# A change to a kernel

A Trainium2 kernel in Tile. Each change is traced through the code before it is run; then its result is given, and at the end why.

## The inputs

From the reference program:

~~~python
kernel_name = 'mk_seq_postln_d1_jaxref_r2_db3043'
_drawn_inputs = setup_inputs
def setup_inputs(seed: int=0):
    np.random.seed(seed)
    _w = jnp.asarray
    def _L0_attn_setup():
        import jax, jax.numpy as jnp
        import numpy as np
        import math
        D_MODEL = 512
        NHEAD = 16
        M = 128
        D_K = D_MODEL // NHEAD
        EPS = 1e-06
        def create_orf(key, d_k, m):
            k1, k2 = jax.random.split(key)
            n_blocks = math.ceil(m / d_k)
            blocks = jax.random.normal(k1, (n_blocks, d_k, d_k), dtype=jnp.float32)
            q, _ = jnp.linalg.qr(blocks)
            scale = jnp.linalg.norm(jax.random.normal(k2, (m, d_k), dtype=jnp.float32), axis=1)
            return scale[:, None] * q.reshape(-1, d_k)[:m]
        def feature_map(x, orf):
            m, d_k = orf.shape
            proj = x @ orf.T / d_k ** 0.25
            norm = jnp.sum(x * x, axis=-1, keepdims=True) / (2.0 * math.sqrt(d_k))
            return (jnp.exp(proj - norm) + EPS) / math.sqrt(m)
        key = jax.random.key(seed)
        ks = jax.random.split(key, 10)
        s = 1.0 / math.sqrt(D_MODEL)
        inp = {'x': jax.random.normal(ks[0], (4, 2048, D_MODEL), dtype=jnp.float32)}
        names = ['q', 'k', 'v', 'o']
        for i, n in enumerate(names):
            inp[f'W{n}'] = jax.random.uniform(ks[1 + 2 * i], (D_MODEL, D_MODEL), dtype=jnp.float32, minval=-s, maxval=s)
            inp[f'b{n}'] = jax.random.uniform(ks[2 + 2 * i], (D_MODEL,), dtype=jnp.float32, minval=-s, maxval=s)
        inp['orf'] = create_orf(ks[9], D_K, M)
        return inp
    _L0_attn_in = _L0_attn_setup()
    def _L0_ffn_setup():
        import jax, jax.numpy as jnp
        import numpy as np
        EPS = 1e-05
        @jax.custom_vjp
        def ste_quantize(w):
            scale = jnp.maximum(jnp.mean(jnp.abs(w)), EPS)
            return jnp.clip(jnp.round(w / scale), -1.0, 1.0)
        def _ste_fwd(w):
            return (ste_quantize(w), None)
        def _ste_bwd(_, g):
            return (g,)
        ste_quantize.defvjp(_ste_fwd, _ste_bwd)
        key = jax.random.key(seed)
        k1, k2 = jax.random.split(key)
        x = jax.random.normal(k1, (8, 4096, 512), dtype=jnp.float32)
        weight = jax.random.normal(k2, (512, 512), dtype=jnp.float32) * 0.02
        return {'x': x, 'weight': weight}
    _L0_ffn_in = _L0_ffn_setup()
    _d = {'L0_attn_x': _L0_attn_in['x'], 'L0_attn_Wq': _L0_attn_in['Wq'], 'L0_attn_bq': _L0_attn_in['bq'], 'L0_attn_Wk': _L0_attn_in['Wk'], 'L0_attn_bk': _L0_attn_in['bk'], 'L0_attn_Wv': _L0_attn_in['Wv'], 'L0_attn_bv': _L0_attn_in['bv'], 'L0_attn_Wo': _L0_attn_in['Wo'], 'L0_attn_bo': _L0_attn_in['bo'], 'L0_attn_orf': _L0_attn_in['orf'], 'L0_ffn_weight': _L0_ffn_in['weight']}
    _x0 = _d['L0_attn_x']
    _d['L0_attn_x'] = jax.random.normal(jax.random.fold_in(jax.random.key(seed), 1), (8, 1024, 512), dtype=_x0.dtype)
    del _x0
    return _d
def setup_inputs(seed=0):
    import zlib
    import numpy as np
    out = dict(_drawn_inputs(seed))
    spreads = {}
    factors = {}
    for name, (base, spread) in spreads.items():
        noise = np.random.default_rng([zlib.crc32(name.encode()), seed]).standard_normal(out[name].shape)
        drawn = base * np.exp(spread * noise) if base else spread * noise
        out[name] = jnp.asarray(drawn.astype(out[name].dtype))
    for name, factor in factors.items():
        out[name] = (out[name] * factor).astype(out[name].dtype)
    return out
~~~

## The kernel

This version passes the check below.

~~~python
import bisect
import math
from contextlib import ExitStack
import concourse.bass as bass
import concourse.tile as tile
from concourse import mybir
from concourse._compat import with_exitstack
from concourse.masks import make_identity
F32 = mybir.dt.float32
F16 = mybir.dt.float16
AF = mybir.ActivationFunctionType
ALU = mybir.AluOpType
AX = mybir.AxisListType
PSUM = bass.MemoryType.PSUM
DRAM = bass.MemoryType.DRAM
P = 128
NB, L, D = 8, 1024, 512
NTOK = NB * L
H, DK, M = 16, 32, 128
TB = 512
NBLK = NTOK // TB
BPB = L // TB
NTT = TB // P
KT = D // P
HPT = P // DK
EPS_F = 1e-6
EPS_LN = 1e-5
EPS_Q = 1e-5
ORF_SCALE = float(DK) ** -0.25
NEG_NORM = -1.0 / (2.0 * math.sqrt(DK))
QK_SCALE = 2.0**8
QK_MAX = 2.0**15
NORM_SCALE = NEG_NORM / QK_SCALE**2
ORF_UP = 2.0**7
NORM_ROW = QK_SCALE * ORF_UP
NORM_LOW = 2.0**10
EXP_SCALE = 1.0 / NORM_ROW
X1_SCALE = 2.0**8
NF = 3 * DK + 2
SPLITTER = 2.0**23 + 1.0
TINY = 1e-30
XBUFS = 8
YBUFS = 5
EBUFS = 10
STAGING = {"k": "rb", "v": "esum", "q": "rb", "o": "xraw"}
class Order:
    def __init__(self):
        self.tensor, self.others = [], []
    def pe(self, place, length, fn, *args):
        step = {"place": place, "length": length, "fn": fn, "args": args, "n": len(self.tensor)}
        self.tensor.append(step)
        return step
    def gen(self, places, length, gen):
        places = list(places)
        for n, place in enumerate(places):
            if n == len(places) - 1:
                step = self.pe(place, length, lambda: [None for _ in gen])
            else:
                self.pe(place, length, lambda: next(gen, None))
        return step
    def at(self, place, fn, *args):
        self.others.append((None, place, len(self.others), fn, args))
    def after(self, step, delay, fn, *args):
        self.others.append((step, delay, len(self.others), fn, args))
    def emit(self):
        steps = sorted(self.tensor, key=lambda s: (s["place"], s["n"]))
        now, places, times = -1e9, [], []
        for s in steps:
            s["start"] = max(now, s["place"])
            s["end"] = now = s["start"] + s["length"]
            places.append(s["place"])
            times.append(s["start"])
        out = [(s["start"], 0, s["n"], s["fn"], s["args"]) for s in steps]
        for step, d, n, fn, args in self.others:
            if step is None:
                k = bisect.bisect_right(places, d) - 1
                time = d if k < 0 else max(d, times[k])
            else:
                time = step["end"] + d
            out.append((time, 1, n, fn, args))
        for _, _, _, fn, args in sorted(out, key=lambda s: s[:3]):
            fn(*args)
@with_exitstack
def tile_postln_layer(
    ctx: ExitStack,
    tc: tile.TileContext,
    x: bass.AP,
    xT: bass.AP,
    wqT: bass.AP,
    wkT: bass.AP,
    wvT: bass.AP,
    woT: bass.AP,
    bqT: bass.AP,
    bkT: bass.AP,
    bv: bass.AP,
    bo: bass.AP,
    orfT3: bass.AP,
    wfT: bass.AP,
    rows: bass.AP,
    pick: bass.AP,
    out: bass.AP,
):
    nc = tc.nc
    const = ctx.enter_context(tc.tile_pool(name="const", bufs=1))
    sb = ctx.enter_context(tc.tile_pool(name="sb", bufs=2))
    dram = ctx.enter_context(tc.tile_pool(name="dram", bufs=16, space=DRAM))
    pj = ctx.enter_context(tc.tile_pool(name="pj", bufs=6, space=PSUM))
    pacc = ctx.enter_context(tc.tile_pool(name="pacc", bufs=1, space=PSUM))
    def ctile(shape, dt, name):
        return const.tile(shape, dt, tag=name, name=name)
    def half(name):
        return sb.tile([P, TB], F32, tag="half", name=name, bufs=11)
    def block(tag, name):
        return sb.tile([P, KT, TB], F32, tag=tag, name=name, bufs=1)
    def small(shape, name, bufs=4):
        return sb.tile(shape, F32, tag="s" + "_".join(str(n) for n in [*shape, bufs]), name=name, bufs=bufs)
    ident = ctile([P, P], F32, "ident")
    make_identity(nc, ident)
    ones = ctile([P, P], F32, "ones")
    nc.gpsimd.memset(ones, 1.0)
    order = Order()
    class Largest:
        def __init__(self, name):
            self.name, self.parts = name, None
        def piece(self, kt, raw):
            if self.parts is None:
                self.parts = small([P, KT], f"amax_{self.name}", 8)
            nc.vector.tensor_reduce(self.parts[:, kt : kt + 1], raw, AX.X, ALU.max, apply_absolute_value=True)
        def whole(self, raw):
            self.parts = small([P, KT], f"amax_{self.name}", 8)
            nc.vector.tensor_reduce(self.parts, raw, AX.X, ALU.max, apply_absolute_value=True)
        def close(self):
            self.col = small([P, 1], f"acol_{self.name}", 24)
            nc.vector.tensor_reduce(self.col, self.parts, AX.X, ALU.max)
        def turn(self):
            ps = pj.tile([P, P], F32, tag="pj", name=f"amt_{self.name}")
            nc.tensor.matmul(ps[0:1, :], self.col, ident, start=True, stop=True)
            self.turned = ps
        def across(self):
            self.row = small([P, 1], f"arow_{self.name}", 24)
            nc.vector.tensor_reduce(self.row[0:1, :], self.turned[0:1, :], AX.X, ALU.max)
        def spread(self):
            self.all = pj.tile([P, 2], F32, tag="pj", name=f"ams_{self.name}")
            nc.tensor.matmul(self.all[:, 0:1], ones[0:1, :], self.row[0:1, :], start=True, stop=True)
        def keep(self, out):
            nc.vector.tensor_scalar_max(out, self.all[:, 0:1], TINY)
        def steps(self, place, gap=3.0):
            step = order.pe(place, 0.15, self.turn)
            order.after(step, 0.2, self.across)
            return order.pe(place + gap, 0.15, self.spread)
    def power_of_two(out, m, name):
        a = small([P, 1], f"pa_{name}", 24)
        nc.vector.tensor_scalar_mul(a, m, SPLITTER)
        b = small([P, 1], f"pb_{name}", 24)
        nc.vector.tensor_sub(b, a, m)
        nc.vector.tensor_sub(out, a, b)
    def scale_pair(up, down, m, name):
        p = small([P, 1], f"pp_{name}", 24)
        power_of_two(p, m, name)
        nc.vector.tensor_scalar_mul(down, p, 2.0**-14)
        nc.vector.reciprocal(up, down)
    xm = ctile([P, NBLK], F32, "xm")
    xup = ctile([P, NBLK], F32, "xup")
    xdown = ctile([P, NBLK], F32, "xdown")
    wm = ctile([P, 4], F32, "wm")
    wup = ctile([P, 4], F32, "wup")
    wdn = ctile([P, 4], F32, "wdn")
    vsum_w = ctile([P, 1], F32, "vsum_w")
    WHICH = {"k": 0, "v": 1, "q": 2, "o": 3}
    weights = {}
    class W:
        def __init__(self, src, which):
            self.src, self.which, self.c = src, which, slice(WHICH[which], WHICH[which] + 1)
            self.largest = Largest(f"w{which}")
        def load(self):
            self.raw = block(STAGING[self.which], f"wraw_{self.which}")
            nc.sync.dma_start(self.raw, self.src.rearrange("(k p) o -> p k o", p=P))
        def measure(self):
            self.largest.whole(self.raw)
            self.largest.close()
        def scale(self):
            c = self.c
            self.largest.keep(wm[:, c])
            scale_pair(wup[:, c], wdn[:, c], wm[:, c], f"w{self.which}")
            if self.which in "kq":
                nc.vector.tensor_scalar_mul(wdn[:, c], wdn[:, c], QK_SCALE)
        def tiles(self):
            self.h = ctile([P, KT, D], F16, f"wh_{self.which}")
            self.l = ctile([P, KT, D], F16, f"wl_{self.which}")
            weights[self.which] = self
        def high(self, kt):
            nc.scalar.activation(self.h[:, kt, :], self.raw[:, kt, :], AF.Copy, scale=wup[:, self.c])
        def low(self, kt):
            c, raw = self.c, self.raw[:, kt, :]
            nc.vector.scalar_tensor_tensor(
                self.l[:, kt, :], raw, wup[:, c], self.h[:, kt, :], op0=ALU.mult, op1=ALU.subtract
            )
        def total(self):
            ps = pj.tile([P, 2], F32, tag="pj", name=f"wtot_{self.which}")
            nc.tensor.matmul(ps[:, 0:1], ones, self.largest.col, start=True, stop=True)
            self.totals = ps
        def keep_total(self):
            nc.vector.tensor_copy(vsum_w, self.totals[:, 0:1])
    class X:
        def __init__(self, t):
            self.t, self.c = t, slice(t, t + 1)
            self.h, self.l = [], []
            self.down, self.bounds = {}, {}
            self.largest = Largest(f"x{t}")
        def load(self):
            t = self.t
            self.raw = block("xraw", f"xraw_{t}")
            nc.sync.dma_start(self.raw, xT.rearrange("(k p) n -> p k n", p=P)[:, :, t * TB : (t + 1) * TB])
        def measure(self):
            self.largest.whole(self.raw)
            self.largest.close()
        def scale(self):
            t, c = self.t, self.c
            self.largest.keep(xm[:, c])
            scale_pair(xup[:, c], xdown[:, c], xm[:, c], f"x{t}")
        def unscale(self, which):
            for w in which:
                d = small([P, 1], f"down_{w}_{self.t}", 24)
                nc.vector.tensor_mul(d, xdown[:, self.c], wdn[:, weights[w].c])
                self.down[w] = d
                if w in "kq":
                    up = small([P, 1], f"up_{w}_{self.t}", 24)
                    nc.vector.reciprocal(up, d)
                    bias = biases[w]
                    top = small([P, KT], f"top_{w}_{self.t}", 12)
                    nc.vector.tensor_scalar_mul(top, bias.top, up)
                    bottom = small([P, KT], f"bottom_{w}_{self.t}", 12)
                    nc.vector.tensor_scalar_mul(bottom, bias.bottom, up)
                    self.bounds[w] = top, bottom
        def high(self, kt):
            t, c = self.t, self.c
            xh = sb.tile([P, TB], F16, tag="xh", name=f"xh_{t}_{kt}", bufs=XBUFS)
            nc.scalar.activation(xh, self.raw[:, kt, :], AF.Copy, scale=xup[:, c])
            self.h.append(xh)
        def low(self, kt):
            t, c = self.t, self.c
            xl = sb.tile([P, TB], F16, tag="xl", name=f"xl_{t}_{kt}", bufs=XBUFS)
            nc.vector.scalar_tensor_tensor(
                xl, self.raw[:, kt, :], xup[:, c], self.h[kt], op0=ALU.mult, op1=ALU.subtract
            )
            self.l.append(xl)
    def project(w, xs, i, name):
        ps = pj.tile([P, TB], F32, tag="pj", name=name)
        c = slice(i * P, (i + 1) * P)
        n = 0
        for a, b in ((w.h, xs.h), (w.l, xs.h), (w.h, xs.l)):
            for kt in range(KT):
                nc.tensor.matmul(ps, a[:, kt, c], b[kt], start=(n == 0), stop=(n == 3 * KT - 1))
                n += 1
            if n < 3 * KT:
                yield
        return ps
    def token_product(ah, al, tt, w, name):
        c = slice(tt * P, (tt + 1) * P)
        ps = pj.tile([P, D], F32, tag="pj", name=name)
        n = 0
        for a, wt in ((ah, w.h), (ah, w.l), (al, w.h)):
            for kt in range(KT):
                nc.tensor.matmul(ps, a[kt][:, c], wt[:, kt, :], start=(n == 0), stop=(n == 3 * KT - 1))
                n += 1
            if n < 3 * KT:
                yield
        return ps
    ws = {which: W(src, which) for which, src in (("k", wkT), ("v", wvT), ("q", wqT), ("o", woT))}
    for w in ws.values():
        w.tiles()
    x0, w0 = X(0), ws["k"]
    w0.raw, x0.raw = block(STAGING["k"], "wraw_k"), block("xraw", "xraw_0")
    for kt in range(KT):
        nc.sync.dma_start(w0.raw[:, kt, :], wkT[kt * P : (kt + 1) * P, :])
        nc.scalar.dma_start(x0.raw[:, kt, :], xT[kt * P : (kt + 1) * P, 0:TB])
        w0.largest.piece(kt, w0.raw[:, kt, :])
        x0.largest.piece(kt, x0.raw[:, kt, :])
    class Bias:
        def __init__(self, src, which):
            self.b = ctile([P, KT], F32, f"b{which}_sb")
            self.top = ctile([P, KT], F32, f"b{which}_top")
            self.bottom = ctile([P, KT], F32, f"b{which}_bottom")
            nc.scalar.dma_start(self.b, src)
        def scale(self):
            nc.vector.tensor_scalar_mul(self.b, self.b, QK_SCALE)
            nc.vector.tensor_scalar(self.top, self.b, -1.0, QK_MAX, op0=ALU.mult, op1=ALU.add)
            nc.vector.tensor_scalar(self.bottom, self.b, -1.0, -QK_MAX, op0=ALU.mult, op1=ALU.add)
    bk = Bias(bkT, "k")
    bq = Bias(bqT, "q")
    biases = {"k": bk, "q": bq}
    bv_sb = ctile([P, D], F32, "bv_sb")
    nc.scalar.dma_start(bv_sb, bv.rearrange("(o d) -> o d", o=1).to_broadcast([P, D]))
    bo_sb = ctile([P, D], F32, "bo_sb")
    nc.scalar.dma_start(bo_sb, bo.rearrange("(o d) -> o d", o=1).to_broadcast([P, D]))
    row_sb = ctile([P, KT + 2], F32, "row_sb")
    nc.scalar.dma_start(row_sb, rows)
    sel = ctile([P, DK], F32, "sel")
    nc.gpsimd.memset(sel, 0.0)
    selv = sel.rearrange("p (a b) -> p a b", b=HPT)
    for j in range(HPT):
        nc.gpsimd.memset(selv[DK * j : DK * (j + 1), :, j], 1.0)
    neg_half = ctile([P, 1], F32, "neg_half")
    nc.gpsimd.memset(neg_half, -0.5)
    of = ctile([NF, M], F16, "of")
    setup = sb.tile([P, KT, M], F32, tag="rest", name="setup", bufs=2)
    o_raw, o_s, o_l, n_row = (setup[:, n, :] for n in range(4))
    feats = slice(0, 3 * DK)
    nc.scalar.dma_start(o_raw[feats], orfT3)
    def features():
        nc.vector.tensor_scalar(o_s[feats], o_raw[feats], ORF_SCALE, ORF_UP, op0=ALU.mult, op1=ALU.mult)
        nc.vector.tensor_copy(of[feats, :], o_s[feats])
        nc.vector.tensor_sub(o_l[feats], o_s[feats], of[feats, :])
        nc.vector.tensor_copy(of[2 * DK : 3 * DK, :], o_l[2 * DK : 3 * DK])
        nc.vector.memset(n_row[3 * DK : NF], NORM_ROW / NORM_LOW)
        nc.vector.memset(n_row[3 * DK : 3 * DK + 1], NORM_ROW)
        nc.vector.tensor_copy(of[3 * DK : NF, :], n_row[3 * DK : NF])
    skv_all = ctile([P, NB, KT], F32, "skv_all")
    sks_all = ctile([P, NB], F32, "sks_all")
    oup = ctile([P, NB], F32, "oup")
    odown = ctile([P, NB], F32, "odown")
    bv_max = ctile([P, 1], F32, "bv_max")
    class Ternary:
        def __init__(self):
            self.w = ctile([P, KT, D], F16, "tern")
            self.scale = ctile([P, 1], F32, "wscale")
            self.down = ctile([P, 1], F32, "wdown")
        def load(self):
            self.raw = block("rb", "wraw_f")
            nc.sync.dma_start(self.raw, wfT.rearrange("(k p) o -> p k o", p=P))
        def sums(self):
            self.sum = sb.tile([P, KT], F32, tag="wsum", name="wsum", bufs=1)
            nc.vector.tensor_reduce(self.sum, self.raw, AX.X, ALU.add, apply_absolute_value=True)
        def total(self):
            self.ps = pj.tile([P, KT], F32, tag="pj", name="tot_ps")
            nc.tensor.matmul(self.ps, ones, self.sum, start=True, stop=True)
        def scales(self):
            tot = sb.tile([P, 1], F32, tag="tot", name="tot", bufs=1)
            nc.vector.tensor_reduce(tot, self.ps, AX.X, ALU.add)
            nc.vector.tensor_scalar(self.scale, tot, 1.0 / (D * D), EPS_Q, op0=ALU.mult, op1=ALU.max)
            nc.vector.tensor_scalar_mul(self.down, self.scale, 1.0 / X1_SCALE)
            self.bounds = sb.tile([P, 2], F32, tag="hs", name="hs", bufs=1)
            nc.vector.tensor_scalar_mul(self.bounds[:, 0:1], self.scale, 0.5)
            nc.vector.tensor_scalar_mul(self.bounds[:, 1:2], self.scale, -0.5)
        def split(self, kt):
            lt = half(f"lt_{kt}")
            raw, hs = self.raw[:, kt, :], self.bounds
            nc.vector.tensor_scalar(lt, raw, hs[:, 1:2], None, op0=ALU.is_lt)
            nc.vector.scalar_tensor_tensor(self.w[:, kt, :], raw, hs[:, 0:1], lt, op0=ALU.is_gt, op1=ALU.subtract)
    tern = Ternary()
    class Stacked:
        def __init__(self, t, which, bias, xs):
            self.t, self.which, self.bias, self.xs = t, which, bias, xs
            self.ps, self.sqs, self.ds, self.st, self.part, self.rest = {}, {}, {}, {}, {}, {}
        def proj(self, i):
            self.ps[i] = yield from project(weights[self.which], self.xs, i, f"{self.which}_ps_{self.t}_{i}")
        def clamp(self, i):
            ps = self.ps[i]
            top, bottom = self.xs.bounds[self.which]
            nc.vector.tensor_scalar(ps, ps, top[:, i : i + 1], bottom[:, i : i + 1], op0=ALU.min, op1=ALU.max)
        def high(self, i):
            tag = f"{self.which}_{self.t}_{i}"
            part = sb.tile([P, 2, TB], F16, tag="part", name=f"part_{tag}", bufs=3)
            sq = sb.tile([P, TB], F32, tag="sq", name=f"sq_{tag}", bufs=4)
            b, down = self.bias.b[:, i : i + 1], self.xs.down[self.which]
            nc.scalar.activation(part[:, 1, :], self.ps[i], AF.Identity, bias=b, scale=down)
            nc.scalar.activation(sq, self.ps[i], AF.Square, bias=b, scale=down)
            self.part[i], self.sqs[i] = part, sq
        def remainder(self, i):
            self.rest[i] = sb.tile([P, TB], F32, tag="rest", name=f"rest_{self.which}_{self.t}_{i}", bufs=2)
            nc.vector.scalar_tensor_tensor(
                self.rest[i],
                self.ps[i],
                self.xs.down[self.which],
                self.part[i][:, 1, :],
                op0=ALU.mult,
                op1=ALU.subtract,
            )
        def low(self, i):
            nc.scalar.activation(
                self.part[i][:, 0, :], self.rest[i], AF.Identity, bias=self.bias.b[:, i : i + 1]
            )
        def spill(self, i, r):
            if i not in self.ds:
                self.ds[i] = dram.tile([2, DK, HPT, TB], F16, tag="ds", name=f"ds_{self.which}_{self.t}_{i}")
            nc.sync.dma_start(self.ds[i][r].rearrange("d j t -> j d t"), self.part[i][:, r, :])
        def project(self, i, places):
            step = gen(places, 0.87, self.proj(i))
            after(step, 0.3, self.clamp, i)
            after(step, 1.2, self.high, i)
            after(step, 3.0, self.remainder, i)
            after(step, 3.0, self.spill, i, 1)
            after(step, 4.2, self.low, i)
            after(step, 5.5, self.spill, i, 0)
        def norm(self):
            self.nps = pj.tile([P, TB], F32, tag="pj", name=f"n_ps_{self.which}_{self.t}")
            for i in range(KT):
                nc.tensor.matmul(self.nps[DK * i : DK * (i + 1), :], sel, self.sqs[i], start=True, stop=True)
        def norm_high(self):
            self.n2 = sb.tile([P, 2, TB], F16, tag="n", name=f"n_{self.which}_{self.t}", bufs=1)
            nc.scalar.mul(self.n2[:, 0, :], self.nps, NORM_SCALE)
        def norm_rest(self):
            self.nr = half(f"nr_{self.which}_{self.t}")
            nc.vector.scalar_tensor_tensor(
                self.nr, self.nps, NORM_SCALE, self.n2[:, 0, :], op0=ALU.mult, op1=ALU.subtract
            )
        def norm_low(self):
            nc.scalar.mul(self.n2[:, 1, :], self.nr, NORM_LOW)
        def norm_store(self):
            self.dn = dram.tile([P, 2, TB], F16, tag="dn", name=f"dn_{self.which}_{self.t}", bufs=3)
            nc.sync.dma_start(self.dn, self.n2)
        def norms(self, place):
            step = pe(place, 0.6, self.norm)
            after(step, 0.3, self.norm_high)
            after(step, 1.8, self.norm_rest)
            after(step, 3.0, self.norm_low)
            after(step, 4.0, self.norm_store)
        def stack(self, i):
            st = sb.tile([P, HPT, TB], F16, tag="st", name=f"st_{self.which}_{self.t}_{i}", bufs=5)
            ds = self.ds[i].rearrange("r d j t -> (r d) j t")
            nc.sync.dma_start(st[0 : 2 * DK], ds)
            nc.sync.dma_start(st[2 * DK : 3 * DK], ds[DK : 2 * DK])
            self.st[i] = st
        def stack_norm(self, i):
            nc.sync.dma_start(
                self.st[i][3 * DK : NF], self.dn[DK * i : DK * i + HPT].rearrange("j r t -> r j t")
            )
    class KBlock(Stacked):
        def __init__(self, t, xs):
            super().__init__(t, "k", bk, xs)
            self.b, self.half = divmod(t, BPB)
            self.vps, self.vs, self.eps, self.es = {}, {}, {}, {}
        def v(self, tt):
            self.vps[tt] = yield from token_product(
                self.xs.h, self.xs.l, tt, weights["v"], f"v_ps_{self.t}_{tt}"
            )
        def v_bias(self, tt):
            self.vs[tt] = half(f"v_{self.t}_{tt}")
            nc.vector.scalar_tensor_tensor(
                self.vs[tt], self.vps[tt], self.xs.down["v"], bv_sb, op0=ALU.mult, op1=ALU.add
            )
        def v_sum(self, tt, sums):
            vs = self.vs
            if self.half == 0 and tt == 0:
                return
            if self.half == 0 and tt == 1:
                sums["v"] = sb.tile([P, D], F32, tag="vsum", name=f"vsum_{self.b}", bufs=1)
                nc.gpsimd.tensor_tensor(sums["v"], vs[0], vs[1], op=ALU.add)
            else:
                nc.gpsimd.tensor_tensor(sums["v"], sums["v"], vs[tt], op=ALU.add)
        def values(self, tt, places, sums):
            step = gen(places, 0.87, self.v(tt))
            after(step, 0.3, self.v_bias, tt)
            after(step, 1.3, self.v_sum, tt, sums)
        def product(self, i, tt):
            c = slice(tt * P, (tt + 1) * P)
            ps = pj.tile([P, HPT, M], F32, tag="pj", name=f"kf_ps_{self.t}_{i}_{tt}")
            for j in range(HPT):
                nc.tensor.matmul(ps[:, j, :], self.st[i][0:NF, j, c], of, start=True, stop=True)
            self.eps[i, tt] = ps
        def exp(self, i, tt):
            e = sb.tile([P, HPT, M], F32, tag="e", name=f"e_{self.t}_{i}_{tt}", bufs=EBUFS)
            nc.scalar.activation(e, self.eps[i, tt], AF.Exp, scale=EXP_SCALE)
            self.es[i, tt] = e
        def e_sum(self, i, tt, sums):
            if self.half == 0 and i == 0 and tt == 1:
                sums["e"] = block("esum", f"esum_{self.b}")
            if self.half == 0 and tt == 0:
                return
            es = sums["e"][:, i, :]
            before = es
            if self.half == 0 and tt == 1:
                before = self.es[i, 0].rearrange("p j m -> p (j m)")
            nc.gpsimd.tensor_tensor(es, before, self.es[i, tt].rearrange("p j m -> p (j m)"), op=ALU.add)
        def feature(self, i, tt, place, sums):
            step = pe(place, 0.23, self.product, i, tt)
            after(step, 0.3, self.exp, i, tt)
            after(step, 1.3, self.e_sum, i, tt, sums)
        def kv(self, i, sums):
            b = self.b
            if self.half == 0 and i == 0:
                sums["kvt"] = pacc.tile([P, D], F32, tag="kvt", name=f"kvt_ps_{b}")
            for tt in range(NTT):
                first = self.half == 0 and tt == 0
                last = self.half == BPB - 1 and tt == NTT - 1
                e = self.es[i, tt]
                for j in range(HPT):
                    nc.tensor.matmul(
                        sums["kvt"][DK * j : DK * (j + 1), i * P : (i + 1) * P],
                        self.vs[tt][:, i * P + DK * j : i * P + DK * (j + 1)],
                        e[:, j, :],
                        start=(first and i == 0),
                        stop=last,
                        skip_group_check=True,
                    )
        def v_total(self, sums):
            self.vs_ps = pj.tile([P, KT, 2], F32, tag="pj", name=f"vs_ps_{self.b}")
            for i in range(KT):
                nc.tensor.matmul(
                    self.vs_ps[:, i, :], sums["v"][:, i * P : (i + 1) * P], ones[:, 0:2], start=True, stop=True
                )
        def close_kv(self, sums):
            b = self.b
            vse = sb.tile([P, KT, 2], F32, tag="vse", name=f"vse_{b}", bufs=1)
            nc.vector.tensor_scalar_mul(vse, self.vs_ps, EPS_F)
            kvt = sb.tile([P, KT, M], F32, tag="t3", name=f"kvt_{b}", bufs=3)
            for i in range(KT):
                nc.vector.tensor_scalar_add(kvt[:, i, :], sums["kvt"][:, i * P : (i + 1) * P], vse[:, i, 0:1])
            self.red = sb.tile([P, KT + 1], F32, tag="red", name=f"red_{b}", bufs=1)
            nc.vector.tensor_reduce(self.red[:, 0:KT], kvt, AX.X, ALU.add)
            nc.vector.tensor_scalar_mul(skv_all[:, b, :], self.red[:, 0:KT], EPS_F)
            self.closed = [kvt]
        def k_total(self, sums):
            self.ks_ps = pj.tile([P, KT, M], F32, tag="pj", name=f"ks_ps_{self.b}")
            for j in range(HPT):
                nc.tensor.matmul(
                    self.ks_ps[DK * j : DK * (j + 1), :, :],
                    ones[:, 0:DK],
                    sums["e"][:, :, j * M : (j + 1) * M],
                    start=True,
                    stop=True,
                )
        def close_sums(self):
            b = self.b
            kst = sb.tile([P, KT, M], F32, tag="t3", name=f"kst_{b}", bufs=3)
            for i in range(KT):
                nc.vector.tensor_scalar(
                    kst[:, i, :], self.ks_ps[:, i, :], L * EPS_F, row_sb[:, i : i + 1], op0=ALU.add, op1=ALU.mult
                )
            red = self.red
            nc.vector.tensor_reduce(red[:, KT : KT + 1], kst, AX.XY, ALU.add)
            nc.vector.tensor_scalar(
                sks_all[:, b : b + 1], red[:, KT : KT + 1], EPS_F, row_sb[:, KT : KT + 1], op0=ALU.mult, op1=ALU.add
            )
            self.closed.append(kst)
        def turn(self, n):
            self.tp = pj.tile([P, KT, P], F32, tag="pj", name=f"kv_tp_{self.b}_{n}")
            for i in range(KT):
                nc.tensor.transpose(self.tp[:, i, :], self.closed[n][:, i, :], ident)
        def keep(self, n):
            if n == 0:
                kvs[self.b] = sb.tile([P, 2, D], F32, tag="kv", name=f"kv_{self.b}", bufs=1)
            nc.vector.tensor_copy(kvs[self.b][:, n, :], self.tp.rearrange("p i d -> p (i d)"))
        def out_scale(self):
            b = self.b
            c = slice(b, b + 1)
            m = small([P, 1], f"vm_{b}", 24)
            nc.vector.tensor_max(m, xm[:, self.t - 1 : self.t], xm[:, self.t : self.t + 1])
            m2 = small([P, 1], f"vm2_{b}", 24)
            nc.vector.tensor_scalar(m2, m, vsum_w, float(KT), op0=ALU.mult, op1=ALU.mult)
            m3 = small([P, 1], f"vm3_{b}", 24)
            nc.vector.tensor_add(m3, m2, bv_max)
            scale_pair(oup[:, c], odown[:, c], m3, f"o{b}")
            nc.vector.tensor_mul(odown[:, c], odown[:, c], wdn[:, weights["o"].c])
        def close(self, places, sums):
            after(pe(places[0], 0.4, self.v_total, sums), 0.3, self.close_kv, sums)
            after(pe(places[1], 0.7, self.k_total, sums), 0.3, self.close_sums)
            after(pe(places[2], 0.45, self.turn, 0), 0.3, self.keep, 0)
            after(pe(places[2] + 1.5, 0.45, self.turn, 1), 0.3, self.keep, 1)
            at(places[2] + 3.0, self.out_scale)
    kvs = {}
    class QBlock(Stacked):
        def __init__(self, t, xs):
            super().__init__(t, "q", bq, xs)
            self.b = t // BPB
            self.qps, self.qf, self.nums, self.num, self.y = {}, {}, {}, {}, {}
            self.ohs, self.ols, self.x1t = {}, {}, {}
            self.ops, self.tps, self.x1h, self.rs, self.mv, self.ve = {}, {}, {}, {}, {}, {}
        def product(self, n):
            i, j = divmod(n, HPT)
            self.qps[n] = pj.tile([P, TB], F32, tag="pj", name=f"qf_ps_{self.t}_{n}")
            nc.tensor.matmul(self.qps[n], of, self.st[i][0:NF, j, :], start=True, stop=True)
        def exp(self, n):
            e = sb.tile([P, TB], F32, tag="e", name=f"qf_{self.t}_{n}", bufs=EBUFS)
            nc.scalar.activation(e, self.qps[n], AF.Exp, scale=EXP_SCALE)
            self.qf[divmod(n, HPT)] = e
        def feature(self, n, place):
            after(pe(place, 0.23, self.product, n), 0.3, self.exp, n)
        def products(self, i):
            kvl = kvs[self.b]
            if i == 0:
                self.den = pacc.tile([P, TB], F32, tag="acc", name=f"den_{self.t}")
            ps = pj.tile([P, TB], F32, tag="pj", name=f"num_ps_{self.t}_{i}")
            for n, (to, first, last) in enumerate(((ps, True, True), (self.den, i == 0, i == KT - 1))):
                for j in range(HPT):
                    nc.tensor.matmul(
                        to[DK * j : DK * (j + 1), :],
                        kvl[:, n, i * P + DK * j : i * P + DK * (j + 1)],
                        self.qf[i, j],
                        start=first,
                        stop=last,
                        skip_group_check=True,
                    )
            self.nums[i] = ps
        def numerator(self, i):
            self.num[i] = half(f"num_{self.t}_{i}")
            nc.scalar.activation(self.num[i], self.nums[i], AF.Identity, bias=skv_all[:, self.b, i : i + 1])
        def denominator(self):
            t, b = self.t, self.b
            rd = sb.tile([P, TB], F32, tag="t3", name=f"rd_{t}", bufs=3)
            nc.scalar.activation(rd, self.den, AF.Identity, bias=sks_all[:, b : b + 1])
            self.rd = rd
        def denominator_store(self):
            self.dd = dram.tile([H, TB], F32, tag="dd", name=f"dd_{self.t}", bufs=2)
            for j in range(HPT):
                nc.sync.dma_start(self.dd[KT * j : KT * (j + 1)], self.rd[DK * j : DK * j + KT, :])
        def recip_load(self):
            n = H * TB // P
            self.r0 = sb.tile([P, n], F32, tag="r0", name=f"r0_{self.t}", bufs=2)
            nc.sync.dma_start(self.r0, self.dd.rearrange("h (c n) -> (h c) n", n=n))
        def recip(self):
            nc.vector.reciprocal(self.r0, self.r0)
            nc.vector.tensor_scalar_mul(self.r0, self.r0, oup[:, self.b : self.b + 1])
        def recip_store(self):
            n = H * TB // P
            self.dr = dram.tile([H, TB], F32, tag="dr", name=f"dr_{self.t}", bufs=2)
            nc.sync.dma_start(self.dr.rearrange("h (c n) -> (h c) n", n=n), self.r0)
        def recip_spread(self):
            self.rb = block("rb", f"rb_{self.t}")
            for j in range(HPT):
                nc.sync.dma_start(
                    self.rb[DK * j : DK * (j + 1)].rearrange("p i t -> p (i t)"),
                    self.dr[KT * j : KT * (j + 1)].rearrange("(o i) t -> o (i t)", o=1).to_broadcast([DK, KT * TB]),
                )
        def attend(self, i, place):
            step = pe(place, 1.9, self.products, i)
            after(step, 0.3, self.numerator, i)
            if i == KT - 1:
                after(step, 0.9, self.denominator)
                after(step, 2.0, self.denominator_store)
                for n, fn in enumerate((self.recip_load, self.recip, self.recip_store, self.recip_spread)):
                    after(step, (5.5, 8.5, 10.0, 12.5)[n], fn)
        def quotient(self, i):
            nc.vector.tensor_mul(self.num[i], self.num[i], self.rb[:, i, :])
        def out_high(self, i):
            self.ohs[i] = sb.tile([P, TB], F16, tag="oh", name=f"oh_{self.t}_{i}", bufs=4)
            nc.scalar.copy(self.ohs[i], self.num[i])
        def out_low(self, i):
            self.ols[i] = sb.tile([P, TB], F16, tag="ol", name=f"ol_{self.t}_{i}", bufs=4)
            nc.vector.tensor_tensor(self.ols[i], self.num[i], self.ohs[i], op=ALU.subtract)
        def divide(self, i, place):
            at(place, self.quotient, i)
            at(place + 0.9, self.out_high, i)
            at(place + 2.4, self.out_low, i)
        def moments(self, tt, name):
            st = sb.tile([P, 6], F32, tag="bst", name=f"st_{name}", bufs=4)
            nc.vector.bn_stats(st, self.y[tt])
            mv = sb.tile([P, 2], F32, tag="mv", name=f"mv_{name}", bufs=8)
            nc.vector.bn_aggr(mv, st)
            ve = sb.tile([P, 1], F32, tag="ve", name=f"ve_{name}", bufs=8)
            nc.vector.tensor_scalar_add(ve, mv[:, 1:2], EPS_LN)
            self.mv[name], self.ve[name] = mv, ve
        def power(self, name):
            self.rs[name] = sb.tile([P, 1], F32, tag="rs", name=f"rs_{name}", bufs=8)
            nc.gpsimd.tensor_tensor(self.rs[name], self.ve[name], neg_half, op=ALU.pow)
        def shift(self, name):
            self.ve[name] = sb.tile([P, 1], F32, tag="mr", name=f"mr_{name}", bufs=8)
            nc.vector.scalar_tensor_tensor(
                self.ve[name], self.mv[name][:, 0:1], -1.0, self.rs[name], op0=ALU.mult, op1=ALU.mult
            )
        def apply(self, tt, name):
            y = self.y[tt]
            nc.scalar.activation(y, y, AF.Identity, bias=self.ve[name], scale=self.rs[name])
        def layernorm(self, step, tt, name):
            after(step, 1.1, self.moments, tt, name)
            after(step, 2.5, self.power, name)
            after(step, 3.7, self.shift, name)
            after(step, 4.2, self.apply, tt, name)
        def residual(self, tt):
            t = self.t
            r0 = t * TB + tt * P
            if t >= NBLK - 2:
                if tt == 0:
                    self.y4 = block(("xraw", "esum")[t % 2], f"y_{t}")
                self.y[tt] = self.y4[:, tt, :]
            else:
                self.y[tt] = sb.tile([P, D], F32, tag="y", name=f"y_{t}_{tt}", bufs=YBUFS)
            nc.sync.dma_start(self.y[tt], x[r0 : r0 + P, :])
        def residual_bias(self, tt):
            y = self.y[tt]
            nc.gpsimd.tensor_tensor(y, y, bo_sb, op=ALU.add)
        def attn(self, tt):
            self.ops[tt] = yield from token_product(
                self.ohs, self.ols, tt, weights["o"], f"o_ps_{self.t}_{tt}"
            )
        def attn_add(self, tt):
            y = self.y[tt]
            nc.vector.scalar_tensor_tensor(
                y, self.ops[tt], odown[:, self.b : self.b + 1], y, op0=ALU.mult, op1=ALU.add
            )
        def output(self, tt, places):
            step = gen(places, 0.87, self.attn(tt))
            after(step, 0.3, self.attn_add, tt)
            self.layernorm(step, tt, f"a_{self.t}_{tt}")
        def turn(self, tt):
            self.tps[tt] = pj.tile([P, KT, P], F32, tag="pj", name=f"x1_tp_{self.t}_{tt}")
            for kt in range(KT):
                nc.tensor.transpose(self.tps[tt][:, kt, :], self.y[tt][:, kt * P : (kt + 1) * P], ident)
        def x1_high(self, tt):
            self.x1h[tt] = sb.tile([P, KT, P], F16, tag="x1h", name=f"x1h_{self.t}_{tt}", bufs=4)
            nc.scalar.mul(self.x1h[tt], self.tps[tt], X1_SCALE)
        def x1_low(self, tt):
            xl = sb.tile([P, KT, P], F16, tag="x1l", name=f"x1l_{self.t}_{tt}", bufs=4)
            nc.vector.scalar_tensor_tensor(
                xl, self.tps[tt], X1_SCALE, self.x1h[tt], op0=ALU.mult, op1=ALU.subtract
            )
            self.x1t[tt] = self.x1h[tt], xl
        def turned(self, tt, place):
            step = pe(place, 0.45, self.turn, tt)
            after(step, 0.3, self.x1_high, tt)
            after(step, 1.7, self.x1_low, tt)
        def ffn(self, tt):
            ps = pj.tile([P, D], F32, tag="pj", name=f"f_ps_{self.t}_{tt}")
            n = 0
            for a in self.x1t[tt]:
                for kt in range(KT):
                    nc.tensor.matmul(ps, a[:, kt, :], tern.w[:, kt, :], start=(n == 0), stop=(n == 2 * KT - 1))
                    n += 1
                if n < 2 * KT:
                    yield
            self.ops[tt] = ps
        def ffn_add(self, tt):
            y = self.y[tt]
            nc.vector.scalar_tensor_tensor(y, self.ops[tt], tern.down, y, op0=ALU.mult, op1=ALU.add)
        def store(self, tt):
            r0 = self.t * TB + tt * P
            nc.sync.dma_start(out[r0 : r0 + P, :], self.y[tt])
        def last(self, tt, places):
            step = gen(places, 0.87, self.ffn(tt))
            after(step, 0.3, self.ffn_add, tt)
            self.layernorm(step, tt, f"f_{self.t}_{tt}")
            after(step, 5.3, self.store, tt)
    at, gen, pe, after = order.at, order.gen, order.pe, order.after
    U = 74.0
    blocks = [(KBlock(t, xs), QBlock(t, xs)) for t, xs in ((t, x0 if t == 0 else X(t)) for t in range(NBLK))]
    sums = [{} for _ in range(NB)]
    at(-16.0, w0.largest.close)
    at(-16.0, x0.largest.close)
    w0.largest.steps(-15.0, 1.5)
    x0.largest.steps(-14.9, 1.5)
    at(-13.0, w0.scale)
    at(-12.5, x0.scale)
    for kt in range(KT):
        at(-10.0 + 2.0 * kt, w0.high, kt)
        at(-9.9 + 2.0 * kt, x0.high, kt)
        at(-9.0 + 2.0 * kt, w0.low, kt)
        at(-8.9 + 2.0 * kt, x0.low, kt)
    at(-2.0, bk.scale)
    at(-1.0, x0.unscale, "k")
    at(12.0, bq.scale)
    at(18.0, features)
    at(50.0, lambda: nc.vector.tensor_reduce(bv_max, bv_sb, AX.X, ALU.max, apply_absolute_value=True))
    for n, which in enumerate("vqo"):
        w, a = ws[which], (1.0, 13.0, 23.0)[n]
        at(a - 11.0, w.load)
        at(a, w.measure)
        step = w.largest.steps(a + 3.0, 2.0)
        after(step, 0.2, w.scale)
        if which != "o":
            after(step, 0.5, x0.unscale, which)
        if which == "v":
            after(pe(a + 7.0, 0.1, w.total), 0.3, w.keep_total)
        for kt in range(KT):
            after(step, 1.0 + 1.6 * kt, w.high, kt)
            after(step, 1.8 + 1.6 * kt, w.low, kt)
    at(52.0, tern.load)
    at(66.0, tern.sums)
    after(pe(69.0, 0.1, tern.total), 0.3, tern.scales)
    for kt in range(KT):
        at(71.0 + kt, tern.split, kt)
    for t in range(NBLK):
        k, q = blocks[t]
        a = U * t
        s = sums[k.b]
        early = t < 2
        if t > 0:
            xs = k.xs
            p = a - 46.0 if t > 1 else a - 20.0
            at(a - 72.0 if t > 1 else a - 36.0, xs.load)
            at(p, xs.measure)
            step = xs.largest.steps(p + 4.0)
            after(step, 0.2, xs.scale)
            after(step, 0.4, xs.unscale, "kvq")
            for kt in range(KT):
                gap = 2.5 if t > 1 else 1.6
                at(p + 9.0 + gap * kt, xs.high, kt)
                at(p + 9.0 + gap * kt + (3.0 if t > 1 else 1.2), xs.low, kt)
        k0, v0, q0 = (0.0, 14.5, 29.0) if t == 0 else (0.0, 28.5, 41.5)
        ks, vs, qs = (3.0, 3.0, 4.0) if t == 0 else (3.6, 3.2, 4.6)
        for i in range(KT):
            k.project(i, [a + k0 + ks * i + 1.2 * n for n in range(3)])
            k.values(i, [a + v0 + vs * i + 1.0 * n for n in range(3)], s)
            q.project(i, [a + q0 + qs * i + 1.3 * n for n in range(3)])
            f, fs = (34.0, 1.6) if early else (31.0, 1.9)
            at(a + f - 9.5 + 4 * fs * i, k.stack, i)
            at(a + f - 6.5 + 4 * fs * i, k.stack_norm, i)
            for tt in range(NTT):
                k.feature(i, tt, a + f + fs * (4 * i + tt), s)
            pe(a + (44.0, 51.0, 57.5, 64.5)[i], 1.0, k.kv, i, s)
        k.norms(a + k0 + 18.5)
        q.norms(a + U + 1.5)
        if k.half == BPB - 1:
            k.close([a + 75.0, a + 79.0, a + 85.5], s)
        c, w, lead = a + 2 * U + 8.5, 2.2, 11.0
        if t >= NBLK - 2:
            c, w, lead = NBLK * U + (12.0, 27.0)[t % 2], 0.9, 7.0
        for i in range(KT):
            at(c + 4 * w * i - lead, q.stack, i)
            at(c + 4 * w * i - lead + 0.1, q.stack_norm, i)
            q.attend(i, c + w * (4 * i + 3) + (2.3 if w > 1.0 else 1.6))
        for n in range(KT * HPT):
            q.feature(n, c + w * n)
        u = a + 3 * U
        y, r, m, d, f = u - 13.6, u + 9.0, u + 2.0, u + 16.0, u + 45.0
        ys, rs, ms, fs = 4.6, 1.5, 2.2, 5.0
        if t >= NBLK - 3:
            n = t - NBLK + 3
            u = NBLK * U
            d = u + (0.0, 55.0, 67.5)[n]
            y = u + (-13.6, 0.0, 20.0)[n]
            r = (-1.0 if n == 0 else -12.0) + d
            m = d - (8.0, 6.5, 6.5)[n]
            f = u + (42.0, 77.5, 88.0)[n]
            ys, rs, ms, fs = (4.6 if n == 0 else 0.5), (4.2 if n == 0 else 1.5), 1.4, 2.0
        for i in range(KT):
            q.divide(i, m + ms * i)
        for tt in range(NTT):
            at(y + ys * tt, q.residual, tt)
            at(r + rs * tt, q.residual_bias, tt)
            q.output(tt, [d + 3.2 * tt + n for n in range(3)])
            q.turned(tt, d + 3.2 * tt + 11.0)
            q.last(tt, [f + fs * tt + n for n in range(2)])
    engines = mybir.EngineType
    with tc.manual_schedule(engines={engines.PE, engines.Pool, engines.SP, engines.DVE, engines.Activation}):
        order.emit()
_INS = ["x", "xT", "wqT", "wkT", "wvT", "woT", "bqT", "bkT", "bv", "bo", "orfT3", "wfT", "rows", "pick"]
_OUT = ((NTOK, D), "float32")
def _layout(inputs):
    import numpy as _np
    def c(a):
        return _np.ascontiguousarray(a)
    a = {k: _np.asarray(v) for k, v in inputs.items()}
    g = _np.arange(P) % DK
    used = (g < 2 * KT)[:, None] & (g[:, None] % KT == _np.arange(KT))
    rows = _np.zeros((P, KT + 2), _np.float32)
    rows[:, :KT][used] = 1.0
    rows[g >= 2 * KT, KT] = 1.0
    rows[(g >= KT) & (g < 2 * KT), KT + 1] = -1.0
    same = _np.arange(P)[:, None] // DK == _np.arange(P) // DK
    pick = _np.zeros((P, KT, P), _np.float32)
    pick[used[:, :, None] & same[:, None, :]] = 1.0
    x = c(a["L0_attn_x"]).reshape(NTOK, D)
    return {
        "x": x,
        "xT": c(x.T),
        "wqT": c(a["L0_attn_Wq"].T),
        "wkT": c(a["L0_attn_Wk"].T),
        "wvT": c(a["L0_attn_Wv"].T),
        "woT": c(a["L0_attn_Wo"].T),
        "bqT": c(a["L0_attn_bq"].reshape(KT, P).T),
        "bkT": c(a["L0_attn_bk"].reshape(KT, P).T),
        "bv": c(a["L0_attn_bv"]),
        "bo": c(a["L0_attn_bo"]),
        "orfT3": c(_np.concatenate([a["L0_attn_orf"].T] * 3, axis=0)),
        "wfT": c(a["L0_ffn_weight"].T),
        "rows": rows,
        "pick": pick,
    }
def kernel(**inputs):
    import numpy as _np
    import concourse.bacc as _bacc
    import concourse.tile as _tile
    from concourse import mybir as _mybir
    from concourse.bass_utils import run_bass_kernel_spmd as _run
    laid = _layout(inputs)
    nc = _bacc.Bacc("TRN2", target_bir_lowering=False, num_devices=1)
    arrays, args = {}, []
    for name in _INS:
        a = laid[name]
        arrays[f"in_{name}_dram"] = a
        args.append(
            nc.dram_tensor(f"in_{name}_dram", a.shape, _mybir.dt.from_np(a.dtype), kind="ExternalInput").ap()
        )
    shape, dtype = _OUT
    args.append(nc.dram_tensor("out_0_dram", shape, _mybir.dt.from_np(_np.dtype(dtype)), kind="ExternalOutput").ap())
    with _tile.TileContext(nc, schedule_with_timeline_sim=True) as tc:
        tile_postln_layer(tc, *args)
    r = _run(nc, [arrays], core_ids=[0])
    return r.results[0]["out_0_dram"].reshape(NB, L, D)
~~~

## The check

Each version is built for the chip and then run in the instruction-level simulator with its race detector on. The run must end, and the outputs must be finite and agree with the reference within bounds. A version can fail by a data race, a semaphore race, a deadlock, NaN or inf, wrong values, a read of memory that it has not written, or a refusal by the build. The simulator fills memory that was never written with NaN and refuses most reads of bytes that still belong to an earlier tile. Tile gives a tile its slot at its first write; tiles of one tag take their slots in the order in which the code first writes them, while other ready work may be reordered; a deadlock over slots is found when the kernel is built.

## Change 1, to the kernel above

~~~diff
--- before.py
+++ after.py
@@ -816,12 +816,12 @@
         if t >= NBLK - 3:
             n = t - NBLK + 3
             u = NBLK * U
-            d = u + (0.0, 55.0, 67.5)[n]
+            d = u + (0.0, 57.5, 69.5)[n]
             y = u + (-13.6, 0.0, 20.0)[n]
             r = (-1.0 if n == 0 else -12.0) + d
-            m = d - (8.0, 6.5, 6.5)[n]
-            f = u + (42.0, 77.5, 88.0)[n]
-            ys, rs, ms, fs = (4.6 if n == 0 else 0.5), (4.2 if n == 0 else 1.5), 1.4, 2.0
+            m = d - (14.0, 8.5, 8.5)[n]
+            f = u + (42.0, 79.0, 89.0)[n]
+            ys, rs, ms, fs = (4.6 if n == 0 else 0.5), (4.2 if n == 0 else 1.5), (2.2 if n == 0 else 1.6), 2.0
         for i in range(KT):
             q.divide(i, m + ms * i)
         for tt in range(NTT):
~~~

### Trace

1. Hunk list. The single hunk touches only blocks t=13, 14, 15 (n=0, 1, 2), with u=1184.
   - `d` goes 55→57.5 (t=14) and 67.5→69.5 (t=15). It moves `output`, `turned` and, through `r`, `residual_bias`.
   - `m` and its spacing move `quotient`, `out_high`, `out_low` (tags "oh", "ol", `bufs=4`; reads of "rb").
   - `f` moves `ffn`, `ffn_add`, `store`. No shape, tag or operand changes.

2. What order means here. `manual_schedule` names PE, Pool, SP, DVE and Activation, and `emit` calls the functions sorted by time. The places therefore fix each engine's stream, and a stalled instruction holds everything behind it on that engine. The Trainium skill's PSUM page calls ScalarE, VectorE and GpSimdE strict FIFO, with matmuls in program order.

3. t=13: `m`=1170, formerly 1176. Is `self.rb` made before `quotient`? The last `attend` has place 1153.8, but PE is behind there. Adding lengths from 1126 (t=12 output, t=15 values and features, t=13 attends), it ends near 1163.1, so `recip_spread` falls near 1175.6. `quotient(0)` is an `at`, so it takes the start time of the last PE step with place ≤1170, the t=12 ffn piece at 1170, which starts near 1182.1. `rb` is made first. This is closed by `time = d if k < 0 else max(d, times[k])`.

4. t=13 "oh"/"ol": the t=12 readers have places 1126 to 1137.6, well before. No conflict.

5. t=14: d=1241.5, m=1233. Quotients are at 1233, 1234.6, 1236.2, 1237.8. The t=14 `recip_spread` is near 1225.5. The t=15 one, which reuses the single "rb" slot, follows an attend ending near 1228.8, so about 1241.3, after 1237.8. This order is sound.

6. t=15: d=1253.5, m=1245. Quotients are at 1245, 1246.6, 1248.2, 1249.8; `out_high` at 1245.9, 1247.5, 1249.1, 1250.7; `out_low` at 1247.4, 1249.0, 1250.6, 1252.2. Which t=14 readers hold those slots? In `token_product`, pieces 0 and 1 read `ah`, piece 2 reads `al`. With `bufs=4`, `oh(15,0)` needs `oh(14,0)` free, whose last reader is piece 1 of `attn(3)`. `ol(15,0)` needs piece 2 of `attn(3)`.

7. PE places for t=14. `attn(0)`: 1241.5, 1242.5, 1243.5. `attn(1)`: 1244.7, 1245.7, 1246.7. `attn(2)`: 1247.9 onward. `attn(3)`: 1251.1, 1252.1, 1253.1. `turned(0)` is at d+11=1252.5. So PE order is piece 1 (1252.1), `turn(0)` (1252.5), piece 2 (1253.1). Block 13's ffn ends near 1235, so there is no backlog and these times are actual starts.

8. Does `out_high(15,0)` trap PE? It waits for piece 1 at 1252.1, ahead of `turn(0)`. PE reaches it without the turn, so this wait alone does not close a cycle.

9. Does `out_low(15,0)` trap PE? It sits on DVE at 1247.4 and waits for piece 2 at 1253.1, behind `turn(0)`. `turn(0)` reads `self.y[0]` after `apply(0)` wrote it. `apply` needs `shift(0)`, also on DVE. `attn(0)` ends at 1243.5+0.87=1244.37, so `moments` is at 1245.47, `power` at 1246.87, `shift` at 1248.07, `apply` at 1248.57. `shift` at 1248.07 is emitted after `out_low(15,0)` at 1247.4.

10. The ring: DVE `out_low(15,0)` waits for PE piece 2; piece 2 sits behind `turn(0)`; `turn(0)` waits for ACT `apply(0)`; `apply(0)` waits for DVE `shift(0)`, behind `out_low(15,0)`. Nothing outside it can free the "ol" slot.

11. Comparison with the old numbers: d=1239 ended `attn(0)` at 1241.87 and gave `shift(0)` 1245.57, before `out_low(15,0)` at 1247.4 (m was 1245 then too). Piece 1 (1249.6) also preceded `turn(0)` (1250.0). The old order had no ring. Moving t=14 by 2.5 while t=15's `m` stayed at 1245 creates it.

12. Remaining places: t=15 `recip_spread` (1241.3) precedes its quotient (1245). `ffn` of t=14 at 1263 follows its last turn at 1262.1; it is not reached.

13. Weighing: no race or bad operand appears, and the wait ring is fixed by printed places and FIFO queues, independent of latencies. The forecast is a deadlock at the "ol" slot handover from t=14 to t=15, probably reported while building.

Verdict before the run: it deadlocks (chance of passing: 4 in 100).

### Result

The version deadlocked.

~~~text
DeadlockException: Deadlock detected!
Tile ol_15_0_15359 (needed by I-15360, InstTensorTensor from kernel.py::640) is waiting for a slot of tag 'ol' of pool 'sb' (bufs=4); all of that tag's slots are held by ol_14_0_15271, ol_14_1_15288, ol_14_2_15301, ol_14_3_15309.
If the tiles on a line above must be live at the same time, raise bufs= for their tag or give some of them another tag.
  line 886, in kernel: with _tile.TileContext(nc, schedule_with_timeline_sim=True) as tc:
~~~

## Trying a fix

Steps 9 to 11 found this ring. The message's `ol_15_0`, refused a slot of tag 'ol' with `bufs=4` while `ol_14_0` to `ol_14_3` hold all four, is `out_low(15,0)` at 1247.4, ahead of `shift(0)` at 1248.07. Block 15's offset 8.5 in `m` must shrink.

~~~diff
--- before.py
+++ after.py
@@ -820,5 +820,5 @@
             y = u + (-13.6, 0.0, 20.0)[n]
             r = (-1.0 if n == 0 else -12.0) + d
-            m = d - (14.0, 8.5, 8.5)[n]
+            m = d - (14.0, 8.5, 6.0)[n]
             f = u + (42.0, 79.0, 89.0)[n]
             ys, rs, ms, fs = (4.6 if n == 0 else 0.5), (4.2 if n == 0 else 1.5), (2.2 if n == 0 else 1.6), 2.0
~~~

Block 15's `m` becomes 1247.5, so `out_low(15,0)` falls at 1249.9, behind `shift(0)` at 1248.07. `out_high(15,0)` at 1248.4 waits only for piece 1 at 1252.1, ahead of `turn(0)`. The risk is lateness: the last `out_high` falls at 1253.2, before `attn(0)` starts near 1253.97, and the last `out_low` near 1254.84, before piece 2 near 1255.71. No space is added, so a pass is likely. Chance of passing: 92 in 100.

The patched version passed the check.

The run confirms that 6.0 clears the ring; it was not run on a chip. The patch cures the fault and gives up 2.5 of block 15's lead. In the forecast, "1253.2", "1253.97", "1254.84" and "1255.71" should be 1253.42, 1254.29, 1255.16 and 1256.03, in the same order. "waits only for piece 1" omits `quotient(0)`, already queued. "must shrink" is too strong: the message also offers a larger `bufs=` for the tag, which was not tried. The other hunk lines were not tested alone.

## Why change 1 failed

The deciding rule is the code's fixed order: `order.emit` sorts by computed time and `manual_schedule` keeps that order on all five engines, so a write that waits for a slot holds back what stands behind it on its engine. The slot's last reader must not depend on anything held back in that way, including through work queued ahead of that reader.

Before the change, the places alone protected these lines: block 15's `m` stood 6.0 after block 14's `d`, which let DVE pass `shift(0)` first. The change cut that distance to 3.5.

On a chip. The build stops while the instructions are being ordered, so no program exists and nothing reaches a chip.

The trace in hindsight. Steps 9 and 10 decided it, and the message names that tile and those four holders, though not the other links of the ring. Step 8 rightly cleared `oh`, and step 11's old places recount correctly. Step 7 is slightly false where it calls its places actual starts: piece 1 of `attn(3)` runs from 1252.1 to 1252.97, so by the code's own rule `turn(0)` starts at 1252.97 and piece 2 near 1253.42, in the same order. Step 2 rested on reading `manual_schedule` as keeping the emitted order, which both results fit. The runs settle that the `ol` handover from t=14 to t=15 fails at 8.5 and holds at 6.0. Steps 3 and 4 on t=13, and step 5 on "rb", are unrefuted: the patched version keeps those times and passes. Step 12's quotient of t=15 moves from 1245 to 1247.5, still after `recip_spread`.

To carry over. When a change alters the distance between the places of two blocks in a hand-ordered schedule, compare each write that waits for a shared slot with the same-engine instructions that the slot's last reader depends on, including those that work queued ahead of that reader depends on.
